# A change to a kernel

A Trainium2 kernel in raw Bass. Each change is traced through the code before it is run; then its result is given, and at the end why.

## The inputs

From the reference program:

~~~python
kernel_name = 'mk_decoder_postln_d1_seqx_r8_4ce92a'
~~~

The reference program's inputs, by name, type and shape:

~~~text
x: float32 [16, 64, 256]
ctx_512: float32 [16, 64, 64]
L0_attn_slope_rate: float32 [16, 1, 1]
L0_attn_w_qkv: float32 [256, 6144]
L0_attn_w_gate: float32 [256, 2048]
L0_attn_w_out: float32 [2048, 256]
L0_attn_rms_weight: float32 [2048]
L0_xattn_Wc: float32 [256, 256]
L0_xattn_bc: float32 [256]
L0_ffn_Wg: float32 [8, 256]
L0_ffn_w1: float32 [8, 704, 256]
L0_ffn_w3: float32 [8, 704, 256]
L0_ffn_w2: float32 [8, 256, 704]
~~~

## The kernel

This version passes the check below. Parts that the changes do not touch are left out, as marked.

~~~python
from contextlib import ExitStack
import concourse.bass as bass
import concourse.mybir as mybir
from concourse.alu_op_type import AluOpType as ALU
ACT = mybir.ActivationFunctionType
F32 = mybir.dt.float32
F32R = mybir.dt.float32r
I32 = mybir.dt.int32
U32 = mybir.dt.uint32
AX_X = mybir.AxisListType.X
P = 128
BATCHES, SEQ, HID = 16, 64, 256
T = BATCHES * SEQ
KT = HID // P
TT = T // P
H, D = 16, 128
HALF = 512
TH = HALF // P
PAIRS = H // 2
STEPS = 2 * H
GROUPS, HD = 4, 16
XH = GROUPS * 4
CTX = GROUPS * HD
VW = 2 * HD + 2
ROWS = 32
NR = P // ROWS
E, INTER = 8, 704
ITILES = -(-INTER // P)
HB = INTER // 2
ITAIL = INTER - (ITILES - 1) * P
# ... lines 31 to 36 left out
def decoder_layer(nc, d):
    with ExitStack() as ctx:
        def sb(name, shape, dt=F32):
            return ctx.enter_context(nc.sbuf_tensor(name, shape, dt))
        def psum(name):
            return ctx.enter_context(nc.psum_tensor(name, [P, 512], F32))
        def sem(name):
            return ctx.enter_context(nc.semaphore(name))
        acc = sb("acc", [P, TT, HID])
        rms_w = sb("rms_w", [P, H])
        slope = sb("slope", [P, H])
        ident = sb("ident", [P, P])
        ones = sb("ones", [P, P])
# ... lines 50 to 55 stand in the diff
        v_all = sb("v_all", [P, BATCHES, GROUPS, VW])
        wc = sb("wc", [P, KT, HID])
        wg = sb("wg", [P, KT, E])
        bc = sb("bc", [P, HID])
        st1 = sb("st1", [P, TT, 6])
        mv1 = sb("mv1", [P, TT, 2])
        rs1 = sb("rs1", [P, TT])
        z2 = [sb(f"z2_{i}", [P, HID]) for i in range(2)]
        st2 = sb("st2", [P, TT, 6])
        mv2 = sb("mv2", [P, TT, 2])
        rs2 = sb("rs2", [P, TT])
        x1T = [sb(f"x1T_{i}", [P, KT, P]) for i in range(2)]
        prob = [sb(f"prob{i}", [P, XH, SEQ]) for i in range(2)]
        pmax = sb("pmax", [P, XH])
        prec = sb("prec", [P, XH])
        probT = [sb(f"probT{i}", [P, 4, P]) for i in range(2)]
        xo = sb("xo", [P, HID])
        xoT = sb("xoT", [P, KT, P])
        x2T = sb("x2T", [P, KT, P])
        ms = sb("ms", [P, TT])
# ... lines 76 to 89 stand in the diff
        lower = sb("lower", [P, TT])
        upper = sb("upper", [P, TT])
        ratio = sb("ratio", [P, TT])
        w_best = [sb(f"w_best{i}", [P, TT]) for i in range(2)]
        w_part = sb("w_part", [P, 4, TT])
        weight = [sb(f"weight{i}", [P, TT]) for i in range(2)]
        counts = sb("counts", [P, E])
# ... lines 97 to 121 left out
        def early(name, shape, dt=F32):
            return region.enter_context(nc.sbuf_tensor(name, shape, dt))
# ... lines 124 to 163 left out
        sc_all = ctx.enter_context(nc.psum_tensor("ps_qkgv", [P, NR, 512], F32))
        ps_q, ps_k, ps_g, ps_v = (sc_all[:, r, :] for r in range(NR))
        ps_s, ps_o, ps_y0, ps_y1 = (psum(n) for n in ("ps_s", "ps_o", "ps_y0", "ps_y1"))
# ... lines 167 to 192 left out
        s_ya = [sem(f"y{i}_added") for i in range(2)]
        s_out = sem("out_stored")
        s_const, s_cm = sem("constants_made"), sem("constants_filled")
        s_zt, s_xz, s_rc = sem("zero_tile"), sem("x_sorted_zeroed"), sem("routing_constants")
        s_xr = sem("x_rows_loaded")
        s_kz, s_vz = sem("k_zeroed"), sem("v_zeroed")
# ... lines 199 to 207 stand in the diff
        s_pr = sem("sum_inverse")
# ... lines 209 to 217 stand in the diff
        s_seen = sem("stores_seen")
        s_row, s_tab = sem("row_table"), sem("tile_tables")
        s_w13, s_w2 = sem("w13_loaded"), sem("w2_loaded")
        s_xt = [sem(f"tile_loaded{i}") for i in range(2)]
# ... lines 222 to 228 left out
        s_ga = [[sem(f"gathered{k}_{t}") for t in range(TT)] for k in range(2)]
        s_c1, s_c2, s_c3, s_c4 = sem("added_first"), sem("added_second"), sem("bn3"), sem("mv3")
        s_e3, s_r3, s_x3 = sem("eps3"), sem("rstd3"), sem("x3_ready")
        ps_sc = [sc_all[:, r, :] for r in range(NR)]
# ... lines 233 to 239 stand in the diff
            last = eng.value_load(steps[0:1, 0:1], min_val=MIN_TILES - 6, max_val=MAX_TILES - 5) + 3
            even = eng.value_load(steps[0:1, 1:2], min_val=0, max_val=1)
            stage(-1, 1, False, True, False)
            stage(0, 0, True, True, False)
# ... lines 244 to 261 left out
        def _(sp):
# ... lines 263 to 282 left out
            for hh in range(2):
                sp.dma_start(ctx_rows[hh * SEQ:(hh + 1) * SEQ, :, :],
                             d["ctx"].rearrange("(b t) d -> t b d", t=SEQ)).then_inc(s_cl, 16)
            sp.wait_ge(s_zt, 1)
            sp.dma_start(sq_acc[:, :].rearrange("p (c n) -> p c n", n=HID),
                         zero[:, None, :].to_broadcast([P, T // HID, HID])).then_inc(s_zero, 16)
            sp.dma_start(acc[:, :, :], zero[:, None, :].to_broadcast([P, TT, HID])).then_inc(s_zero, 16)
            sp.dma_start(k_all[:, :, :, :].rearrange("p b f n -> p b (f n)"),
                         zero[:, None, :].to_broadcast([P, BATCHES, 2 * P])).then_inc(s_kz, 16)
            v_flat = v_all[:, :, :, :].rearrange("p b g n -> p (b g n)")
            sp.dma_start(v_flat.rearrange("p (c n) -> p c n", n=P),
                         zero[:, None, 0:P].to_broadcast([P, BATCHES * GROUPS * VW // P, P])).then_inc(s_vz, 16)
            with sp.Fori(1, PAIRS) as i:
                load_pair(i, False)
            sp.dma_start(x_rows[:, :, :], d["x"].rearrange("(t p) n -> p t n", p=P)).then_inc(s_xr, 16)
# ... lines 298 to 337 left out
        def _(act):
            act.dma_start(slope[:, :], d["slope"].to_broadcast([P, H])).then_inc(s_slope, 16)
            act.wait_ge(s_arg, 1)
            nc.scalar.activation(decay[:, :, :], decay[:, :, :], ACT.Exp, scale=-1.0).then_inc(s_exp, 1)
            act.wait_ge(s_wa[0], 16)
            nc.scalar.activation(wa_h[0][:, :, :, :], wa_raw[0][:, :, :, :], ACT.Copy).then_inc(s_ah, 1)
# ... lines 344 to 353 left out
            def high(s):
                a, c = s // 2, s % 2
                nc.scalar.activation(go_h[a][:, c * HALF:(c + 1) * HALF], go[s % 2][:, :], ACT.Copy).then_inc(s_gh, 1)
            def step(it, s, first):
# ... lines 358 to 369 left out
                if not (first and s == 0):
# ... lines 371 to 373 left out
                    nc.scalar.activation(o_sq[1 - par][:, :], ps_o[:, :], ACT.Square).then_inc(s_sq, 1)
                    high((s - 1) % 4)
                act.wait_ge(s_pg, n + 1)
                nc.scalar.activation(tg[par][:, :], ps_g[:, :], ACT.Tanh, scale=0.5).then_inc(s_g, 1)
# ... lines 378 to 381 left out
            for hh in range(2):
                rows = slice(hh * SEQ, (hh + 1) * SEQ)
                nc.scalar.activation(v_all[rows, :, :, hh * HD:(hh + 1) * HD],
                                     ctx_rows[rows, :, :].rearrange("p b (g d) -> p b g d", g=GROUPS),
                                     ACT.Copy).then_inc(s_va, 1)
            with act.Fori(1, PAIRS) as it:
# ... lines 388 to 391 left out
            nc.scalar.activation(o_sq[(STEPS - 1) % 2][:, :], ps_o[:, :], ACT.Square).then_inc(s_sq, 1)
            high(3)
            def exponentials(q, f):
                act.wait_ge(s_sub, 2 * q + f + 1)
                heads = prob[q % 2][:, f * XH // 2:(f + 1) * XH // 2, :]
# ... lines 397 to 403 stand in the diff
                        act.wait_ge(s_sc, p + 2)
                    nc.scalar.activation(x1T[(p + 3) % 2][:, :, :].rearrange("p k t -> p (k t)"),
                                         ps_o[:, 0:HID], ACT.Copy, scale=HD ** -0.5).then_inc(s_x1T, 1)
                if has(p - 1):
                    act.wait_ge(s_x2t, p)
                    if p >= 2:
# ... lines 410 to 432 stand in the diff
            def row_at(i):
                return act.value_load(one(row, i), min_val=0, max_val=E * T - P)
            first_rows = [row_at(i) for i in range(2)]
            act.wait_ge(s_scat, 2 * TT * 16)
# ... lines 437 to 473 left out
        def _(pool):
            nc.gpsimd.iota(dist[:, :], pattern=[[1, P]], base=0, channel_multiplier=-1,
                           allow_small_or_imprecise_dtypes=True).then_inc(s_dist, 1)
            nc.gpsimd.memset(visible[:, :], 1.0).then_inc(s_vis, 1)
            pool.wait_ge(s_vis, 1)
            nc.gpsimd.affine_select(out=visible[:, :], in_=visible[:, :], compare_op=ALU.is_ge, fill=0.0,
                                    base=0, pattern=[[1, P]], channel_multiplier=-1).then_inc(s_vis, 1)
            pool.wait_ge(s_vis, 2)
            nc.gpsimd.memset(visible[0:SEQ, SEQ:P], 0.0).then_inc(s_vis, 1)
            pool.wait_ge(s_dist, 1)
            pool.wait_ge(s_vis, 3)
            nc.gpsimd.tensor_tensor(dist[:, :], dist[:, :], visible[:, :], ALU.mult).then_inc(s_dist, 1)
            nc.gpsimd.memset(zero[:, :], 0.0).then_inc(s_zt, 1)
            nc.gpsimd.iota(numbers[:, :], pattern=[[1, TABLE]], base=0, channel_multiplier=0,
# ... lines 488 to 494 stand in the diff
            nc.gpsimd.memset(eps_ln[:, :], EPS_LN).then_inc(s_const, 1)
            pool.wait_ge(s_cm, 2)
            nc.gpsimd.affine_select(out=ident[:, :], in_=ident[:, :], compare_op=ALU.not_equal, fill=1.0,
                                    base=0, pattern=[[-1, P]], channel_multiplier=1).then_inc(s_const, 1)
            nc.gpsimd.affine_select(out=before[:, :], in_=ones[:, :], compare_op=ALU.is_gt, fill=0.0,
                                    base=0, pattern=[[1, P]], channel_multiplier=-1).then_inc(s_const, 1)
            pool.wait_ge(s_vz, 16)
            for hh in range(2):
                nc.gpsimd.memset(v_all[hh * SEQ:(hh + 1) * SEQ, :, :, 2 * HD + hh:2 * HD + hh + 1], 1.0
# ... lines 504 to 506 left out
            def add_squares(n, s):
                c = s % 2
                half = sq_acc[:, c * HALF:(c + 1) * HALF]
# ... lines 510 to 512 left out
                nc.gpsimd.tensor_tensor(half, half, o_sq[s % 2][:, :], ALU.add).then_inc(s_sqa, 1)
            for s in range(4):
                add_squares(s, s)
            with pool.Fori(1, PAIRS) as it:
                for s in range(4):
                    add_squares(4 * it + s, s)
            def inv_root(out, var, eps_ready, done, count, eps):
                if eps is not None:
                    nc.gpsimd.tensor_tensor(var, var, eps, ALU.add).then_inc(eps_ready, 1)
                    pool.wait_ge(eps_ready, count)
                nc.gpsimd.tensor_tensor(out, var, mhalf[:, 0:out.shape[1]], ALU.pow).then_inc(done, 1)
            pool.wait_ge(s_const, 4)
            pool.wait_ge(s_ms, 1)
            for ts in (slice(0, 1), slice(1, TT)):
# ... lines 527 to 542 stand in the diff
                for k in range(2):
# ... lines 544 to 565 stand in the diff
                                        ).then_inc(s_ga[k][t], 16)
            def stored(counts, nth):
                n = [pool.value_load(counts[0:1, par:par + 1], min_val=0, max_val=16 * MAX_TILES)
# ... lines 569 to 571 left out
                nc.gpsimd.tensor_tensor(seen[:, nth - 1:nth], ones[:, 0:1], ones[:, 0:1], ALU.add).then_inc(s_seen, 1)
                pool.wait_ge(s_seen, nth)
            pool.wait_ge(s_tab, 1)
            nc.gpsimd.tensor_tensor(seen[:, 0:1], ones[:, 0:1], ones[:, 0:1], ALU.add).then_inc(s_seen, 1)
            pool.wait_ge(s_ordered, 1)
# ... lines 577 to 582 left out
            for half in range(2):
                ts = slice(half * TT // 2, (half + 1) * TT // 2)
                pool.wait_ge(s_c4, (half + 1) * TT // 2)
                inv_root(rs3[:, ts], mv3[:, ts, 1], s_e3, s_r3, half + 1, eps_ln[:, :].to_broadcast([P, TT // 2]))
        @block.vector
        def _(dve):
# ... lines 589 to 591 left out
            nc.vector.tensor_tensor(decay[:, :, :], dist[:, None, :].to_broadcast([P, H, P]),
                                    slope[:, :, None].to_broadcast([P, H, P]), ALU.mult).then_inc(s_arg, 1)
            def split_x(c, base):
# ... lines 595 to 597 left out
                dve.wait_ge(s_hi, base)
                nc.vector.tensor_tensor(xl[:, :, toks], x_raw[:, :, toks], xh[:, :, toks],
                                        ALU.subtract).then_inc(s_xs[c], 1)
            def split_a(i, a, base):
                dve.wait_ge(s_wa[a], 16 * i + 16)
                nc.vector.tensor_copy(wa_h[a][:, :, :, :], wa_raw[a][:, :, :, :]).then_inc(s_hi, 1)
                dve.wait_ge(s_hi, base)
                nc.vector.tensor_tensor(wa_l[a][:, :, :, :], wa_raw[a][:, :, :, :], wa_h[a][:, :, :, :],
                                        ALU.subtract).then_inc(s_wasp[a], 1)
            def split_v(i, base):
# ... lines 608 to 610 left out
                dve.wait_ge(s_hi, base)
                nc.vector.tensor_tensor(wv_l[:, :, :], raw, wv_h[:, :, :], ALU.subtract).then_inc(s_wvsp, 1)
            split_x(0, 1)
            dve.wait_ge(s_ah, 1)
            nc.vector.tensor_tensor(wa_l[0][:, :, :, :], wa_raw[0][:, :, :, :], wa_h[0][:, :, :, :],
                                    ALU.subtract).then_inc(s_wasp[0], 1)
            dve.wait_ge(s_ah, 2)
            nc.vector.tensor_tensor(wv_l[:, :, :], wv_raw[:, :, :, :].rearrange("p k a e -> p k (a e)"),
                                    wv_h[:, :, :], ALU.subtract).then_inc(s_wvsp, 1)
            split_x(1, 2)
            dve.wait_ge(s_exp, 1)
            nc.vector.tensor_tensor(decay[:, :, :], decay[:, :, :],
                                    visible[:, None, :].to_broadcast([P, H, P]), ALU.mult).then_inc(s_decay, 1)
# ... lines 624 to 670 left out
            def scale_out(it):
                dve.wait_ge(s_wo, 16 * it + 16)
                for a in range(2):
                    r = rms_w[:, 2 * it + a:2 * it + a + 1] if isinstance(it, int) \
                        else rms_w[:, bass.ds(2 * it + a, 1)]
                    ins = nc.vector.tensor_scalar(wo_s[:, a, :], wo_raw[:, a, :], r, 0.5, ALU.mult, ALU.mult)
                ins.then_inc(s_wos, 1)
# ... lines 678 to 680 left out
                nc.vector.tensor_tensor(wo_l[:, :, :], wo_s[:, :, :], wo_h[:, :, :], ALU.subtract).then_inc(s_wosp, 1)
# ... lines 682 to 702 left out
            add_out(PAIRS - 1, 0)
            dve.wait_ge(s_pms, 1)
            nc.vector.tensor_scalar(ms[:, :], ps_q[:, 0:TT], 1.0 / (H * D), EPS_RMS, ALU.mult, ALU.add
                                    ).then_inc(s_ms, 1)
            add_out(PAIRS - 1, 1)
            dve.wait_ge(s_xr, 16)
            dve.wait_ge(s_va, 2)
            dve.wait_ge(s_kl, 16 * 16)
            dve.wait_ge(s_rms, 1)
            for b in range(2):
# ... lines 713 to 734 stand in the diff
                    if p >= 1:
                        dve.wait_ge(s_xo, p)
                    nc.vector.reciprocal(prec[:, :].rearrange("p (j h) -> p j h", h=2), got[:, :, 2 * HD:VW]
                                         ).then_inc(s_pr, 1)
                    dve.wait_ge(s_pr, p + 1)
                    if p >= 1:
                        dve.wait_ge(s_xot, p)
                    tt(xo[:, :].rearrange("p (j h d) -> p j h d", h=2, d=HD),
# ... lines 743 to 754 stand in the diff
                    for f in range(2):
                        tt(prob[q % 2][:, 8 * f:8 * f + 8, :].rearrange("p (r h) t -> p r h t", r=NR),
                           sc_all[:, :, f * P:(f + 1) * P].rearrange("p r (h t) -> p r h t", h=2),
                           pmax[:, :].rearrange("p (r f h) -> p r f h", r=NR, f=2)[:, :, f, :, None]
                           .to_broadcast([P, NR, 2, SEQ]), ALU.subtract).then_inc(s_sub, 1)
                if has(p + 4):
# ... lines 761 to 763 left out
                    nc.vector.scalar_tensor_tensor(out=acc[:, q, :], in0=acc[:, q, :], scalar=rms_r[:, q:q + 1],
                                                   in1=x_rows[:, q, :], op0=ALU.mult, op1=ALU.add).then_inc(s_z1, 1)
                    dve.wait_ge(s_z1, q + 1)
# ... lines 767 to 797 stand in the diff
                ins.then_inc(s_r, 1)
                dve.wait_ge(s_r, made[0])
# ... lines 800 to 806 stand in the diff
            table_step(tred(tiles_of[:, :], more[:, :, :], AX_X, ALU.add))
            src = tiles_of
            for i, hop in enumerate((1, 2, 4)):
                dst = run[i % 2]
                nc.vector.tensor_copy(dst[:, 0:hop], src[:, 0:hop])
                table_step(tt(dst[:, hop:], src[:, hop:], src[:, 0:E - hop], ALU.add))
                src = dst
            end = src
            table_step(tt(past[:, :, :], end[:, None, 0:E - 1].to_broadcast([P, NT, E - 1]),
                          numbers[:, :, None].to_broadcast([P, NT, E - 1]), ALU.is_le))
            table_step(ts1(skip[:, :], tiles_of[:, 0:E - 1], -float(P), float(T), ALU.mult, ALU.add))
# ... lines 818 to 827 left out
            ts1(steps[:, 1:2], parity_f[:, :], 1.0, None, ALU.add).then_inc(s_row, 1)
            table_step(tred(expert[:, :], past[:, :, :], AX_X, ALU.add))
            table_step(ts1(wrap[:, :], expert[:, :], float(SLOTS), -float(SLOTS), ALU.is_ge, ALU.mult))
            tt(place[:, :], expert[:, :], wrap[:, :], ALU.add)
            ts1(need[:, :], expert[:, :], 16.0, 16.0, ALU.mult, ALU.add)
            nc.vector.tensor_copy(which[:, :], expert[:, :])
            table_step(ts1(halves_of[:, 1, :], numbers[:, 0:MIN_TILES], 2.0, end[:, E - 2:E - 1],
                           ALU.mult, ALU.is_lt))
            table_step(tred(pairs_f[:, 1:2], halves_of[:, 1, :], AX_X, ALU.add))
            ts1(stores_lo[:, 0:1], pairs_f[:, 1:2], 16.0, None, ALU.mult)
            tt(w_part[:, 0, 0:1], end[:, E - 2:E - 1], pairs_f[:, 1:2], ALU.subtract)
            table_step(tt(w_part[:, 1, 0:1], end[:, E - 1:E], pairs_f[:, 0:1], ALU.subtract))
            ts1(stores_lo[:, 1:2], w_part[:, 0, 0:1], 16.0, None, ALU.mult)
# ... lines 841 to 855 stand in the diff
            weight_step(ts1(w_best[0][:, :], ratio[:, :], 1.0, None, ALU.add))
            weight_step(nc.vector.reciprocal(w_best[0][:, :], w_best[0][:, :]))
            weight_step(tt(w_best[1][:, :], w_best[0][:, :], ratio[:, :], ALU.mult))
            tt(w_part[:, 0, :], w_best[0][:, :], lower[:, :], ALU.mult)
            tt(w_part[:, 1, :], w_best[1][:, :], upper[:, :], ALU.mult)
            tt(w_part[:, 2, :], w_best[0][:, :], upper[:, :], ALU.mult)
            weight_step(tt(w_part[:, 3, :], w_best[1][:, :], lower[:, :], ALU.mult))
            tt(weight[0][:, :], w_part[:, 0, :], w_part[:, 1, :], ALU.add)
            weight_step(tt(weight[1][:, :], w_part[:, 2, :], w_part[:, 3, :], ALU.add))
            nc.vector.memset(counts[:, :], 0.0).then_inc(s_h[1], 1)
            def expert_stage(i, par, h, t, y):
                if h:
                    for c in range(2):
# ... lines 869 to 871 left out
                        tt(hid[:, c * HB:(c + 1) * HB], act_h[:, c * HB:(c + 1) * HB],
                           sc_all[:, 2 * c + 1, 0:HB], ALU.mult).then_inc(s_hm[c], 1)
                if y:
# ... lines 875 to 877 left out
                    nc.vector.tensor_copy(y_rows[1 - par][:, :], ps_x[:, 0:HID]).then_inc(s_yr, 1)
                if h:
# ... lines 880 to 883 left out
                    nc.vector.tensor_copy(hidT[par][0:ITAIL, 5, :], ps_o[0:ITAIL, P:2 * P]).then_inc(s_hT[1], 1)
            expert_steps(dve, expert_stage)
            for t in range(TT):
                dve.wait_ge(s_ga[0][t], 16)
                nc.vector.scalar_tensor_tensor(out=acc[:, t, :], in0=y_got[0][:, t, :], scalar=weight[0][:, t:t + 1],
                                               in1=x2[:, t, :], op0=ALU.mult, op1=ALU.add).then_inc(s_c1, 1)
            for t in range(TT):
                dve.wait_ge(s_ga[1][t], 16)
                dve.wait_ge(s_c1, t + 1)
                nc.vector.scalar_tensor_tensor(out=acc[:, t, :], in0=y_got[1][:, t, :], scalar=weight[1][:, t:t + 1],
                                               in1=acc[:, t, :], op0=ALU.mult, op1=ALU.add).then_inc(s_c2, 1)
                dve.wait_ge(s_c2, t + 1)
                nc.vector.bn_stats(st3[:, t, :], acc[:, t, :]).then_inc(s_c3, 1)
                dve.wait_ge(s_c3, t + 1)
                nc.vector.bn_aggr(mv3[:, t, :], st3[:, t, :]).then_inc(s_c4, 1)
            for half in range(2):
                dve.wait_ge(s_r3, half + 1)
                for u in range(half * TT // 2, (half + 1) * TT // 2):
                    ts1(acc[:, u, :], acc[:, u, :], mv3[:, u, 0:1], rs3[:, u:u + 1],
                        ALU.subtract, ALU.mult).then_inc(s_x3, 1)
        @block.tensor
        def _(pe):
            mm = nc.tensor.matmul
            def keep_busy(n, out, by, moving):
                for _ in range(n):
                    mm(out, by, moving, start=True, stop=True)
            def project(bank, a, which, c, done, first=False):
# ... lines 911 to 914 left out
                for i, (w, x, k) in enumerate(passes):
# ... lines 916 to 923 left out
                    ins = mm(bank[:, :], w[:, k, which, :], x[:, k, toks],
                             start=(i == 0), stop=(i == len(passes) - 1))
                ins.then_inc(done, 1)
            def values(n_v, c, part):
# ... lines 928 to 930 left out
                for j in range(2):
                    t0 = c * HALF + (2 * part + j) * P
                    for i, (x, w, k) in enumerate(passes):
                        ins = mm(ps_v[:, 2 * j * D:2 * (j + 1) * D], x[:, k, t0:t0 + P], w[:, k, :],
                                 start=(i == 0), stop=(i == len(passes) - 1))
                ins.then_inc(s_pv, 1)
            def scores(m, par):
# ... lines 938 to 941 left out
                for j in range(TH):
                    t = slice(j * P, (j + 1) * P)
                    ins = mm(ps_s[:, t], kT[par][:, t], qT[par][:, t], start=True, stop=True)
                ins.then_inc(s_s, 1)
            def attend(m, s, it_of):
# ... lines 947 to 951 left out
                for j in range(TH):
                    t = slice(j * P, (j + 1) * P)
                    ins = mm(ps_o[:, t], v_sb[c][:, j, a, :], pT[s % 2][:, t], start=True, stop=True)
                ins.then_inc(s_o, 1)
            def out_product(i, c):
                pe.wait_ge(s_gl, 4 * i + 3 + c)
                pe.wait_ge(s_wosp, i + 1)
                for b in range(2):
                    if not (isinstance(i, int) and i == 0 and c == 0):
                        pe.wait_ge(s_ya[b], 2 * i + c)
                    for t in range(2):
# ... lines 963 to 965 left out
                        for n, (g, w, a) in enumerate(passes):
                            ins = mm(ps_y[b][:, t * HID:(t + 1) * HID], g[:, t0:t0 + P], w[:, a, :],
                                     start=(n == 0), stop=(n == len(passes) - 1))
                    ins.then_inc(s_y[b], 1)
# ... lines 970 to 1009 left out
            keep_busy(6, ps_q[:, 0:HID], ones[:, :], wc[:, 0, :])
            pe.wait_ge(s_sqa, STEPS)
            for t in range(TT):
                ins = mm(ps_q[:, t:t + 1], sq_acc[:, t * P:(t + 1) * P], ones[:, 0:1], start=True, stop=True)
            ins.then_inc(s_pms, 1)
            out_product(PAIRS - 1, 1)
            pe.wait_ge(s_sq, STEPS)
            pe.wait_ge(s_ya[0], 2 * PAIRS)
            keep_busy(4, ps_s[:, 0:HID], ones[:, :], wc[:, 0, :])
            def turn(bank, src, done, n=KT):
                for k in range(n):
# ... lines 1021 to 1039 stand in the diff
                    if q == 0:
                        pe.wait_ge(s_ms, 1)
                    else:
                        pe.wait_ge(s_sub, 2 * q)
                    for f in range(2):
                        for b in range(2):
                            for r in range(NR):
                                rows = slice(r * ROWS, (r + 1) * ROWS)
                                cols = slice(b * SEQ, (b + 1) * SEQ)
# ... lines 1049 to 1116 stand in the diff
                return (pe.value_load(one(need, i), min_val=16, max_val=16 * E),
                        pe.value_load(one(place, i), min_val=0, max_val=SLOTS - 1))
            first_weights = weights_of(0)
            def expert_stage(i, par, h, t, y):
                nxt = 1 - par
                if h:
# ... lines 1123 to 1125 left out
                    for c in range(2):
                        if later(i, 1):
                            pe.wait_ge(s_hm[c], i)
                        for g in range(2):
                            for k in range(KT):
                                col = g * INTER + c * HB
                                ins = mm(sc_all[:, 2 * c + g, 0:HB], xtT[par][:, k, :],
                                         w13[:, bass.ds(at, 1), k, col:col + HB].rearrange("p a n -> p (a n)"),
                                         start=(k == 0), stop=(k == KT - 1))
                        ins.then_inc(s_h[c], 1)
# ... lines 1136 to 1140 left out
                if y:
# ... lines 1142 to 1148 left out
                    for k in range(ITILES):
                        rows = P if k < ITILES - 1 else ITAIL
                        ins = mm(ps_x[:, 0:HID], hidT[nxt][0:rows, k, :],
                                 w2[0:rows, bass.ds(at1, 1), k, :].rearrange("p a n -> p (a n)"),
                                 start=(k == 0), stop=(k == ITILES - 1))
                    ins.then_inc(s_yd, 1)
                if h:
# ... lines 1156 to 1160 left out
                    for k in range(ITILES):
                        rows = P if k < ITILES - 1 else ITAIL
                        bank, col = (ps_s, k) if k < 4 else (ps_o, k - 4)
                        ins = nc.tensor.transpose(bank[0:rows, col * P:(col + 1) * P], hid[:, k * P:k * P + rows],
                                                  ident[:, :])
                    ins.then_inc(s_ht, 1)
# ... lines 1167 to 1204 left out
~~~

## The check

Each version is built for the chip and then run in the instruction-level simulator with its race detector on. The run must end, and the outputs must be finite and agree with the reference within bounds. A version can fail by a data race, a semaphore race, a deadlock, NaN or inf, wrong values, a read of memory that it has not written, or a refusal by the build. The simulator fills memory that was never written with NaN and refuses most reads of bytes that still belong to an earlier tile. The race detector takes semaphore waits and drains, with what follows from them, as order. Queue order serves between TensorE's matmuls and transposes, except in the row-tile case below; on another engine it does not order a compute instruction's write after an earlier compute instruction's read, whatever the distance. It also counts as data races, when nothing orders them, two engines on one PSUM bank and 32-partition quadrant, reads included; two matmuls from different row tiles of one tiling mode into one bank and quadrant; and two Pool instructions in which different Q7 cores both read or both write the same 16 partitions, the cores being counted from each operand's start partition. A wait on an engine's compute instruction covers its earlier compute instructions. Most reads of SBUF or PSUM bytes last written under another tensor's name are refused, padding included.

## Change 1, to the kernel above

~~~diff
--- before.py
+++ after.py
@@ -50,6 +50,8 @@
         before = sb("before", [P, P])
         mhalf = sb("mhalf", [P, TT])
         eps_ln = sb("eps_ln", [P, 1])
+        off1 = sb("off1", [P, TT])
+        off2 = sb("off2", [P, TT])
         x_rows = sb("x_rows", [P, TT, HID])
         x2 = sb("x2", [P, TT, HID])
         k_all = sb("k_all", [P, BATCHES, 2, P])
@@ -76,14 +78,12 @@
         zero = sb("zero", [P, HID])
         numbers = sb("numbers", [P, TABLE])
         base = sb("base", [P, E])
-        logit = sb("logit", [P, TT, E])
         best = sb("best", [P, TT, E])
         best_at = sb("best_at", [P, TT, E], U32)
         chosen = sb("chosen", [P, TT, 2])
         pick = sb("pick", [P, TT, 2, E])
-        both = sb("both", [P, TT, E])
-        sofar = sb("sofar", [P, TT + 1, E])
-        pos = sb("pos", [P, TT, E])
+        sofar = sb("sofar", [P, TT + 1, 2, E])
+        slot_f = sb("slot_f", [P, TT, 2])
         pos_of = sb("pos_of", [P, TT, 2, E])
         slot_of = sb("slot_of", [P, TT, 2], U32)
         slot = [sb(f"slot{i}", [P, TT], U32) for i in range(2)]
@@ -199,9 +199,9 @@
         s_kl, s_cl, s_wl = sem("k_loaded"), sem("ctx_loaded"), sem("cross_weights_loaded")
         s_va = sem("v_arranged")
         s_pms, s_ms, s_rms = sem("squares_summed"), sem("mean_square"), sem("rms_ready")
-        s_z1, s_b1, s_m1, s_e1, s_r1 = sem("z1"), sem("bn1"), sem("mv1"), sem("eps1"), sem("rstd1")
+        s_z1, s_b1, s_m1, s_e1, s_r1 = sem("z1"), sem("bn1"), sem("mv1"), sem("eps_and_root1"), sem("off1_ready")
         s_x1, s_x1b = sem("x1_ready"), sem("x1_plus_bias")
-        s_z2, s_b2, s_m2, s_e2, s_r2 = sem("z2"), sem("bn2"), sem("mv2"), sem("eps2"), sem("rstd2")
+        s_z2, s_b2, s_m2, s_e2, s_r2 = sem("z2"), sem("bn2"), sem("mv2"), sem("eps_and_root2"), sem("off2_ready")
         s_x2 = sem("x2_ready")
         s_x1t, s_x1T = sem("x1_turned"), sem("x1T_ready")
         s_sc, s_mx, s_sub, s_pe = sem("cross_scores"), sem("row_max"), sem("max_off"), sem("exp_done")
@@ -209,9 +209,9 @@
         s_pt, s_pT = [sem(f"prob_turned{i}") for i in range(2)], [sem(f"probT_ready{i}") for i in range(2)]
         s_pvx, s_xo = sem("cross_values"), sem("xo_ready")
         s_xot, s_xoT, s_wcd = sem("xo_turned"), sem("xoT_ready"), sem("wc_done")
-        s_x2t, s_x2T, s_rt, s_lg = sem("x2_turned"), sem("x2T_ready"), sem("router_done"), sem("logits_ready")
+        s_x2t, s_x2T, s_rt = sem("x2_turned"), sem("x2T_ready"), sem("router_done")
         s_sort, s_at, s_ch, s_pk2 = sem("logits_sorted"), sem("places_found"), sem("choice_numbers"), sem("choice_made")
-        s_both, s_cnt, s_pos, s_po2 = sem("choices_added"), sem("rows_counted"), sem("position_ready"), sem("slots_found")
+        s_both, s_cnt, s_pos = sem("choices_added"), sem("rows_counted"), sem("slot_found")
         s_slots, s_scat, s_ordered = sem("slots_ready"), sem("rows_scattered"), sem("slots_ordered")
         s_tot, s_r, s_w = sem("totals_counted"), sem("table_step"), sem("weight_step")
         s_dif, s_rexp = sem("logit_difference"), sem("ratio_ready")
@@ -233,7 +233,7 @@
         ps_pt = [ps_s, ps_o]
         ps_x1, ps_x = ps_y0, ps_y1
         block = ctx.enter_context(nc.Block())
-        CROSS_STEPS = range(-4, TT + 2)
+        CROSS_STEPS = range(-4, TT + 3)
         def has(p):
             return 0 <= p < TT
         def expert_steps(eng, stage):
@@ -397,7 +397,36 @@
                 ins = nc.scalar.activation(heads, heads, ACT.Exp)
                 if f == 1:
                     ins.then_inc(s_pe, 1)
+            def prob_copy(q, b):
+                act.wait_ge(s_pt[b], q + 1)
+                if q >= 1:
+                    act.wait_ge(s_pvx, q)
+                nc.scalar.activation(probT[b][:, :, :].rearrange("p j t -> p (j t)"),
+                                     ps_pt[b][:, :], ACT.Copy).then_inc(s_pT[b], 1)
             for p in CROSS_STEPS:
+                if has(p + 1):
+                    prob_copy(p + 1, 0)
+                if has(p):
+                    act.wait_ge(s_xot, p + 1)
+                    if p >= 1:
+                        act.wait_ge(s_wcd, p)
+                    nc.scalar.activation(xoT[:, :, :].rearrange("p k t -> p (k t)"),
+                                         ps_x[:, 0:HID], ACT.Copy).then_inc(s_xoT, 1)
+                if has(p + 1):
+                    prob_copy(p + 1, 1)
+                if has(p + 3):
+                    q = p + 3
+                    act.wait_ge(s_r1, q + 1)
+                    nc.scalar.activation(x_rows[:, q, :], acc[:, q, :], ACT.Identity, bias=off1[:, q:q + 1],
+                                         scale=rs1[:, q:q + 1]).then_inc(s_x1, 1)
+                if has(p - 1):
+                    q = p - 1
+                    act.wait_ge(s_r2, q + 1)
+                    nc.scalar.activation(x2[:, q, :], z2[q % 2][:, :], ACT.Identity, bias=off2[:, q:q + 1],
+                                         scale=rs2[:, q:q + 1]).then_inc(s_x2, 1)
+                if has(p + 2):
+                    for f in range(2):
+                        exponentials(p + 2, f)
                 if has(p + 3):
                     act.wait_ge(s_x1t, p + 4)
                     if p + 2 >= 1:
@@ -410,23 +439,6 @@
                         act.wait_ge(s_rt, p - 1)
                     nc.scalar.activation(x2T[:, :, :].rearrange("p k t -> p (k t)"),
                                          ps_s[:, 0:HID], ACT.Copy).then_inc(s_x2T, 1)
-                if has(p):
-                    act.wait_ge(s_xot, p + 1)
-                    if p >= 1:
-                        act.wait_ge(s_wcd, p)
-                    nc.scalar.activation(xoT[:, :, :].rearrange("p k t -> p (k t)"),
-                                         ps_x[:, 0:HID], ACT.Copy).then_inc(s_xoT, 1)
-                if has(p + 2):
-                    exponentials(p + 2, 0)
-                if has(p + 1):
-                    for b in range(2):
-                        act.wait_ge(s_pt[b], p + 2)
-                        if p >= 0:
-                            act.wait_ge(s_pvx, p + 1)
-                        nc.scalar.activation(probT[b][:, :, :].rearrange("p j t -> p (j t)"),
-                                             ps_pt[b][:, :], ACT.Copy).then_inc(s_pT[b], 1)
-                if has(p + 2):
-                    exponentials(p + 2, 1)
             act.wait_ge(s_row, 1)
             def load_tile(r, par):
                 act.dma_start(xt_rows[par][:, :], x_sorted[bass.ds(r, P), :]).then_inc(s_xt[par], 16)
@@ -488,7 +500,9 @@
                            allow_small_or_imprecise_dtypes=True).then_inc(s_rc, 1)
             nc.gpsimd.iota(base[:, :], pattern=[[T, E]], base=0, channel_multiplier=0,
                            allow_small_or_imprecise_dtypes=True).then_inc(s_rc, 1)
-            nc.gpsimd.memset(sofar[:, 0, :], 0.0).then_inc(s_rc, 1)
+            nc.gpsimd.memset(sofar[:, 0, 1, :], 0.0).then_inc(s_rc, 1)
+            nc.gpsimd.iota(sofar[:, 0, 0, :], pattern=[[T // P, E]], base=0, channel_multiplier=0,
+                           allow_small_or_imprecise_dtypes=True).then_inc(s_rc, 1)
             nc.gpsimd.memset(ident[:, :], 0.0).then_inc(s_cm, 1)
             nc.gpsimd.memset(ones[:, :], 1.0).then_inc(s_cm, 1)
             nc.gpsimd.memset(mhalf[:, :], -0.5).then_inc(s_const, 1)
@@ -527,16 +541,8 @@
                 inv_root(rms_r[:, ts], ms[:, ts], None, s_rms, 1, None)
             pool.wait_ge(s_wl, 48)
             def scatter(q):
-                pool.wait_ge(s_pos, q + 1)
-                nc.gpsimd.tensor_tensor(pos_of[:, q, :, :], pick[:, q, :, :],
-                                        pos[:, q, None, :].to_broadcast([P, 2, E]), ALU.mult
-                                        ).then_inc(s_po2, 1)
-                for n, half in enumerate((4, 2, 1)):
-                    pool.wait_ge(s_po2, 4 * q + n + 1)
-                    nc.gpsimd.tensor_tensor(pos_of[:, q, :, 0:half], pos_of[:, q, :, 0:half],
-                                            pos_of[:, q, :, half:2 * half], ALU.add).then_inc(s_po2, 1)
-                pool.wait_ge(s_po2, 4 * q + 4)
-                nc.gpsimd.tensor_copy(slot_of[:, q, :], pos_of[:, q, :, 0]).then_inc(s_slots, 1)
+                pool.wait_ge(s_pos, 2 * q + 2)
+                nc.gpsimd.tensor_copy(slot_of[:, q, :], slot_f[:, q, :]).then_inc(s_slots, 1)
                 pool.wait_ge(s_slots, q + 1)
                 if q == 0:
                     pool.wait_ge(s_xz, 32)
@@ -544,22 +550,26 @@
                     pool.indirect_dma_start(
                         out=x_sorted, out_offset=bass.IndirectOffsetOnAxis(ap=slot_of[:, q, k:k + 1], axis=0),
                         in_=x2[:, q, :], in_offset=None).then_inc(s_scat, 16)
+            def root_and_offset(q, mv, rs, off, eps_and_root, done):
+                inv_root(rs[:, q:q + 1], mv[:, q, 1:2], eps_and_root, eps_and_root, 2 * q + 1, eps_ln[:, :])
+                pool.wait_ge(eps_and_root, 2 * q + 2)
+                nc.gpsimd.tensor_scalar(off[:, q:q + 1], mv[:, q, 0:1], rs[:, q:q + 1], -1.0, ALU.mult, ALU.mult
+                                        ).then_inc(done, 1)
             for p in CROSS_STEPS:
                 if has(p + 3):
                     q = p + 3
                     pool.wait_ge(s_x1, q + 1)
                     nc.gpsimd.tensor_tensor(acc[:, q, :], x_rows[:, q, :], bc[:, :], ALU.add).then_inc(s_x1b, 1)
-                if p == TT - 1:
-                    scatter(p - 2)
+                if has(p - 3) and p < TT:
+                    scatter(p - 3)
                 if has(p + 4):
-                    q = p + 4
-                    pool.wait_ge(s_m1, q + 1)
-                    inv_root(rs1[:, q:q + 1], mv1[:, q, 1:2], s_e1, s_r1, q + 1, eps_ln[:, :])
+                    pool.wait_ge(s_m1, p + 5)
+                    root_and_offset(p + 4, mv1, rs1, off1, s_e1, s_r1)
                 if has(p):
                     pool.wait_ge(s_m2, p + 1)
-                    inv_root(rs2[:, p:p + 1], mv2[:, p, 1:2], s_e2, s_r2, p + 1, eps_ln[:, :])
-                if has(p - 2) and p != TT - 1:
-                    scatter(p - 2)
+                    root_and_offset(p, mv2, rs2, off2, s_e2, s_r2)
+                if has(p - 3) and p >= TT:
+                    scatter(p - 3)
             def gather(k, t):
                 pool.indirect_dma_start(out=y_got[k][:, t, :], out_offset=None, in_=y_sorted,
                                         in_offset=bass.IndirectOffsetOnAxis(ap=slot[k][:, t:t + 1], axis=0)
@@ -713,22 +723,6 @@
                 dve.wait_ge(s_ya[b], 2 * PAIRS)
             tt, tred = nc.vector.tensor_tensor, nc.vector.tensor_reduce
             for p in CROSS_STEPS:
-                if has(p + 3):
-                    q = p + 3
-                    dve.wait_ge(s_r1, q + 1)
-                    nc.vector.tensor_scalar(x_rows[:, q, :], acc[:, q, :], mv1[:, q, 0:1], rs1[:, q:q + 1],
-                                            ALU.subtract, ALU.mult).then_inc(s_x1, 1)
-                if has(p + 2):
-                    q = p + 2
-                    dve.wait_ge(s_sc, q + 1)
-                    tred(pmax[:, :].rearrange("p (r c) -> p r c", r=NR),
-                         sc_all[:, :, 0:2 * P].rearrange("p r (c t) -> p r c t", t=SEQ), AX_X, ALU.max
-                         ).then_inc(s_mx, 1)
-                if has(p - 1):
-                    q = p - 1
-                    dve.wait_ge(s_r2, q + 1)
-                    nc.vector.tensor_scalar(x2[:, q, :], z2[q % 2][:, :], mv2[:, q, 0:1], rs2[:, q:q + 1],
-                                            ALU.subtract, ALU.mult).then_inc(s_x2, 1)
                 if has(p):
                     dve.wait_ge(s_pvx, p + 1)
                     got = ps_x[:, 0:XH // 2 * VW].rearrange("p (j c) -> p j c", c=VW)
@@ -743,12 +737,21 @@
                        got[:, :, 0:2 * HD].rearrange("p j (h d) -> p j h d", h=2),
                        prec[:, :].rearrange("p (j h) -> p j h", h=2)[:, :, :, None]
                        .to_broadcast([P, XH // 2, 2, HD]), ALU.mult).then_inc(s_xo, 1)
-                if has(p - 2):
-                    q = p - 2
+                if has(p - 3):
+                    q = p - 3
                     dve.wait_ge(s_cnt, q + 1)
-                    tt(pos[:, q, :], ps_x1[:, E:2 * E], base[:, :], ALU.add).then_inc(s_pos, 1)
+                    for k in range(2):
+                        nc.vector.tensor_tensor_reduce(out=pos_of[:, q, k, :], in0=ps_x1[:, E:2 * E],
+                                                       in1=pick[:, q, k, :], scale=1.0, scalar=0.0, op0=ALU.mult,
+                                                       op1=ALU.add, accum_out=slot_f[:, q, k:k + 1]).then_inc(s_pos, 1)
                 if has(p + 2):
                     q = p + 2
+                    dve.wait_ge(s_sc, q + 1)
+                    if q >= 1:
+                        dve.wait_ge(s_sub, 2 * q)
+                    tred(pmax[:, :].rearrange("p (r c) -> p r c", r=NR),
+                         sc_all[:, :, 0:2 * P].rearrange("p r (c t) -> p r c t", t=SEQ), AX_X, ALU.max
+                         ).then_inc(s_mx, 1)
                     dve.wait_ge(s_mx, q + 1)
                     if q >= 2:
                         dve.wait_ge(s_pt[1], q - 1)
@@ -767,31 +770,27 @@
                     nc.vector.bn_stats(st1[:, q, :], acc[:, q, :]).then_inc(s_b1, 1)
                     dve.wait_ge(s_b1, q + 1)
                     nc.vector.bn_aggr(mv1[:, q, :], st1[:, q, :]).then_inc(s_m1, 1)
+                if has(p - 2):
+                    q = p - 2
+                    dve.wait_ge(s_rt, q + 1)
+                    nc.vector.max(best[:, q, :], ps_x1[:, 0:E]).then_inc(s_sort, 1)
+                    dve.wait_ge(s_sort, q + 1)
+                    nc.vector.max_index(best_at[:, q, :], best[:, q, :], ps_x1[:, 0:E]).then_inc(s_at, 1)
+                    dve.wait_ge(s_at, q + 1)
+                    tt(pick[:, q, :, :], numbers[:, None, 0:E].to_broadcast([P, 2, E]),
+                       best_at[:, q, 0:2, None].to_broadcast([P, 2, E]), ALU.is_equal).then_inc(s_pk2, 1)
+                    dve.wait_ge(s_pk2, q + 1)
+                    tt(sofar[:, q + 1, :, :], sofar[:, q, :, :], pick[:, q, :, :], ALU.add).then_inc(s_both, 1)
                 if has(p):
                     dve.wait_ge(s_wcd, p + 1)
                     dve.wait_ge(s_x1b, p + 1)
+                    if p >= 2:
+                        dve.wait_ge(s_x2, p - 1)
                     tt(z2[p % 2][:, :], ps_x[:, 0:HID], acc[:, p, :], ALU.add).then_inc(s_z2, 1)
                     dve.wait_ge(s_z2, p + 1)
                     nc.vector.bn_stats(st2[:, p, :], z2[p % 2][:, :]).then_inc(s_b2, 1)
                     dve.wait_ge(s_b2, p + 1)
                     nc.vector.bn_aggr(mv2[:, p, :], st2[:, p, :]).then_inc(s_m2, 1)
-                if has(p - 1):
-                    q = p - 1
-                    dve.wait_ge(s_rt, q + 1)
-                    nc.vector.tensor_copy(logit[:, q, :], ps_x1[:, 0:E]).then_inc(s_lg, 1)
-                    dve.wait_ge(s_lg, q + 1)
-                    nc.vector.max(best[:, q, :], logit[:, q, :]).then_inc(s_sort, 1)
-                    dve.wait_ge(s_sort, q + 1)
-                    nc.vector.max_index(best_at[:, q, :], best[:, q, :], logit[:, q, :]).then_inc(s_at, 1)
-                    dve.wait_ge(s_at, q + 1)
-                    nc.vector.tensor_copy(chosen[:, q, :], best_at[:, q, 0:2]).then_inc(s_ch, 1)
-                    dve.wait_ge(s_ch, q + 1)
-                    tt(pick[:, q, :, :], numbers[:, None, 0:E].to_broadcast([P, 2, E]),
-                       chosen[:, q, :, None].to_broadcast([P, 2, E]), ALU.is_equal).then_inc(s_pk2, 1)
-                    dve.wait_ge(s_pk2, q + 1)
-                    tt(both[:, q, :], pick[:, q, 0, :], pick[:, q, 1, :], ALU.add).then_inc(s_both, 1)
-                    dve.wait_ge(s_both, 2 * q + 1)
-                    tt(sofar[:, q + 1, :], sofar[:, q, :], both[:, q, :], ALU.add).then_inc(s_both, 1)
             made = [0]
             def table_step(ins):
                 made[0] += 1
@@ -800,7 +799,7 @@
             ts1 = nc.vector.tensor_scalar
             NT = TABLE
             dve.wait_ge(s_tot, 1)
-            table_step(nc.vector.tensor_copy(counts[:, :], ps_s[:, 0:E]))
+            table_step(tt(counts[:, :], ps_s[:, 0:E], base[:, :], ALU.subtract))
             table_step(ts1(counts[:, :], counts[:, :], 1.0 / P, None, ALU.mult))
             table_step(tt(more[:, :, :], counts[:, :, None].to_broadcast([P, E, TT]),
                           numbers[:, None, 0:TT].to_broadcast([P, E, TT]), ALU.is_gt))
@@ -841,15 +840,17 @@
             ts1(stores_all[:, 0:1], pairs_f[:, 0:1], 16.0, None, ALU.mult)
             ts1(stores_all[:, 1:2], w_part[:, 1, 0:1], 16.0, None, ALU.mult)
             ts1(free_at[:, :], end[:, :], 1.0, None, ALU.add).then_inc(s_tab, 1)
-            dve.wait_ge(s_po2, 4 * TT)
-            tt(slot[0][:, :], pos_of[:, :, 0, 0], pos_of[:, :, 1, 0], ALU.min)
-            tt(slot[1][:, :], pos_of[:, :, 0, 0], pos_of[:, :, 1, 0], ALU.max).then_inc(s_ordered, 1)
+            dve.wait_ge(s_pos, 2 * TT)
+            tt(slot[0][:, :], slot_f[:, :, 0], slot_f[:, :, 1], ALU.min)
+            tt(slot[1][:, :], slot_f[:, :, 0], slot_f[:, :, 1], ALU.max).then_inc(s_ordered, 1)
             steps_w = [0]
             def weight_step(ins):
                 steps_w[0] += 1
                 ins.then_inc(s_w, 1)
                 dve.wait_ge(s_w, steps_w[0])
             tt(ratio[:, :], best[:, :, 1], best[:, :, 0], ALU.subtract).then_inc(s_dif, 1)
+            nc.vector.tensor_copy(chosen[:, :, :], best_at[:, :, 0:2]).then_inc(s_ch, 1)
+            dve.wait_ge(s_ch, 1)
             tt(lower[:, :], chosen[:, :, 0], chosen[:, :, 1], ALU.is_lt)
             tt(upper[:, :], chosen[:, :, 0], chosen[:, :, 1], ALU.is_gt)
             dve.wait_ge(s_rexp, 1)
@@ -1021,19 +1022,22 @@
                     ins = nc.tensor.transpose(bank[:, k * P:(k + 1) * P], src(k), ident[:, :])
                 ins.then_inc(done, 1)
             for p in CROSS_STEPS:
+                if p < 0:
+                    if p == CROSS_STEPS[0]:
+                        pe.wait_ge(s_ya[1], 2 * PAIRS)
+                    keep_busy(3, ps_x[:, 0:HID], ones[:, :], wc[:, 0, :])
                 if has(p):
-                    pe.wait_ge(s_pe, p + 1)
                     if p >= 1:
-                        if p >= 2:
-                            pe.wait_ge(s_x2T, p - 1)
-                        pe.wait_ge(s_x1T, min(p + 3, TT))
-                    elif p == 0:
-                        pe.wait_ge(s_x1T, 3)
+                        pe.wait_ge(s_z2, p)
                     for b in range(2):
-                        if p >= 1:
-                            pe.wait_ge(s_pT[b], p)
-                        turn(ps_pt[b], lambda j: prob[p % 2][:, 8 * b + 2 * j:8 * b + 2 * j + 2, :]
-                             .rearrange("p h t -> p (h t)"), s_pt[b], 4)
+                        pe.wait_ge(s_pT[b], p + 1)
+                    for j in range(XH // 2):
+                        f, r = j // NR, j % NR
+                        for b in range(2):
+                            ins = mm(ps_x[b * SEQ:(b + 1) * SEQ, j * VW:(j + 1) * VW],
+                                     probT[f][:, r, b * SEQ:(b + 1) * SEQ],
+                                     v_all[:, 2 * p + b, 2 * f + r // 2, :], start=True, stop=True)
+                    ins.then_inc(s_pvx, 1)
                 if has(p + 2):
                     q = p + 2
                     pe.wait_ge(s_x1T, q + 1)
@@ -1049,68 +1053,68 @@
                                 ins = mm(ps_sc[r][cols, f * P:(f + 1) * P], x1T[q % 2][rows, f, cols],
                                          k_all[rows, 2 * q + b, f, :], start=True, stop=True)
                     ins.then_inc(s_sc, 1)
+                if has(p - 3):
+                    q = p - 3
+                    pe.wait_ge(s_both, q + 1)
+                    pe.wait_ge(s_at, min(q + 1, TT))
+                    if q == TT - 1:
+                        pe.wait_ge(s_x2T, TT)
+                        for k in range(2):
+                            ins = mm(ps_s[:, 0:E], ones[:, :], sofar[:, TT, k, :], start=(k == 0), stop=(k == 1))
+                        ins.then_inc(s_tot, 1)
+                    for n, (of, rows) in enumerate(((ones, sofar), (before, pick))):
+                        for k in range(2):
+                            ins = mm(ps_x1[:, E:2 * E], of[:, :], rows[:, q, k, :], start=(n == 0 and k == 0),
+                                     stop=(n == 1 and k == 1))
+                    ins.then_inc(s_cnt, 1)
+                if has(p + 1):
+                    q = p + 1
+                    pe.wait_ge(s_pe, q + 1)
+                    pe.wait_ge(s_x1T, min(q + 2, TT))
+                    if p >= 2:
+                        pe.wait_ge(s_x2T, p - 1)
+                    for b in range(2):
+                        turn(ps_pt[b], lambda j: prob[q % 2][:, 8 * b + 2 * j:8 * b + 2 * j + 2, :]
+                             .rearrange("p h t -> p (h t)"), s_pt[b], 4)
                 if has(p):
-                    if p >= 1:
-                        pe.wait_ge(s_z2, p)
-                    keep_busy(1, ps_x[:, 0:HID], ones[:, :], wc[:, 0, :])
-                if has(p + 3):
-                    q = p + 3
-                    pe.wait_ge(s_x1, q + 1)
-                    if has(p):
-                        pe.wait_ge(s_pT[1], p + 1)
-                    elif q >= 1:
-                        pe.wait_ge(s_x1T, q)
-                    turn(ps_o, lambda k: x_rows[:, q, k * P:(k + 1) * P], s_x1t)
-                if has(p):
-                    for b in range(2):
-                        pe.wait_ge(s_pT[b], p + 1)
-                    for j in range(XH // 2):
-                        f, r = j // NR, j % NR
-                        for b in range(2):
-                            ins = mm(ps_x[b * SEQ:(b + 1) * SEQ, j * VW:(j + 1) * VW],
-                                     probT[f][:, r, b * SEQ:(b + 1) * SEQ],
-                                     v_all[:, 2 * p + b, 2 * f + r // 2, :], start=True, stop=True)
-                    ins.then_inc(s_pvx, 1)
-                if has(p - 1):
-                    q = p - 1
-                    pe.wait_ge(s_x2, q + 1)
-                    if has(p):
-                        pe.wait_ge(s_pT[0], p + 1)
-                    else:
-                        pe.wait_ge(s_x2T, q)
-                    turn(ps_s, lambda k: x2[:, q, k * P:(k + 1) * P], s_x2t)
+                    pe.wait_ge(s_xo, p + 1)
+                    turn(ps_x, lambda k: xo[:, k * P:(k + 1) * P], s_xot)
                 if has(p - 2):
                     q = p - 2
-                    pe.wait_ge(s_both, 2 * q + 2)
-                    pe.wait_ge(s_lg, q + 1)
-                    if q == TT - 1:
-                        pe.wait_ge(s_x2T, TT)
-                        mm(ps_s[:, 0:E], ones[:, :], sofar[:, TT, :], start=True, stop=True).then_inc(s_tot, 1)
-                    mm(ps_x1[:, E:2 * E], ones[:, :], sofar[:, q, :], start=True, stop=False)
-                    mm(ps_x1[:, E:2 * E], before[:, :], both[:, q, :], start=False, stop=True).then_inc(s_cnt, 1)
-                if has(p):
-                    pe.wait_ge(s_x1T, min(p + 4, TT))
-                    keep_busy(1, ps_o[:, 0:HID], ones[:, :], wc[:, 0, :])
-                if has(p - 1):
-                    q = p - 1
                     pe.wait_ge(s_x2T, q + 1)
                     if q >= 1:
-                        pe.wait_ge(s_pos, q)
+                        pe.wait_ge(s_at, q)
+                    if q >= 1:
+                        pe.wait_ge(s_pos, 2 * q)
                     for k in range(KT):
                         ins = mm(ps_x1[:, 0:E], x2T[:, k, :], wg[:, k, :], start=(k == 0), stop=(k == KT - 1))
                     ins.then_inc(s_rt, 1)
-                if has(p):
-                    pe.wait_ge(s_xo, p + 1)
-                    turn(ps_x, lambda k: xo[:, k * P:(k + 1) * P], s_xot)
-                if has(p):
-                    keep_busy(1, ps_s[:, 0:HID], ones[:, :], wc[:, 0, :])
-                elif has(p + 2):
-                    keep_busy(3, ps_s[:, 0:HID], ones[:, :], wc[:, 0, :])
                 if has(p):
                     pe.wait_ge(s_xoT, p + 1)
                     for k in range(KT):
                         ins = mm(ps_x[:, 0:HID], xoT[:, k, :], wc[:, k, :], start=(k == 0), stop=(k == KT - 1))
                     ins.then_inc(s_wcd, 1)
+                if has(p + 3):
+                    q = p + 3
+                    pe.wait_ge(s_x1, q + 1)
+                    if has(p + 1):
+                        pe.wait_ge(s_pT[1], p + 2)
+                    elif q >= 1:
+                        pe.wait_ge(s_x1T, q)
+                    turn(ps_o, lambda k: x_rows[:, q, k * P:(k + 1) * P], s_x1t)
+                if has(p - 1):
+                    q = p - 1
+                    if not has(p):
+                        pe.wait_ge(s_z2, TT)
+                        keep_busy(8, ps_x[:, 0:HID], ones[:, :], wc[:, 0, :])
+                    pe.wait_ge(s_x2, q + 1)
+                    if has(p + 1):
+                        pe.wait_ge(s_pT[0], p + 2)
+                    else:
+                        pe.wait_ge(s_pT[0], TT)
+                        if q >= 1:
+                            pe.wait_ge(s_x2T, q)
+                    turn(ps_s, lambda k: x2[:, q, k * P:(k + 1) * P], s_x2t)
             keep_busy(14, ps_o[:, 0:HID], ones[:, :], wc[:, 0, :])
             pe.wait_ge(s_tab, 1)
             def weights_of(i):
~~~

### Trace

1. The hunks, in order.
 - New off1 and off2 [P,8]. logit, both and pos go; sofar becomes [P,9,2,8]; slot_f [P,8,2] arrives.
 - Semaphores: s_e1/s_e2 now count eps and root, s_r1/s_r2 the offset; s_lg and s_po2 go. CROSS_STEPS is -4..10.
 - ACT: new order, plus x1 and x2 by Identity with pointer bias and scale.
 - Pool: sofar seed, short scatter at lag 3, root_and_offset.
 - DVE: x1/x2 removed, max moved, tensor_tensor_reduce into slot_f, router work at lag 2 straight from ps_x1, counts minus base, later slot and chosen.
 - PE: reordered; four matmuls per count, two for the total; keep_busy moved.

2. Space. Per partition, 768 bytes go (logit, both, pos). sofar grows by 288, and slot_f and the two offsets add 128. The sum shrinks, so no space total is needed.

3. Does the seed give the right base? The iota gives sofar[:,0,0,e] = 8e in each of 128 partitions, and `ones` sums that to 1024e, which is T·e. The k=1 half is memset 0. Count q is ones·(sofar q,0 + sofar q,1) + before·(pick 0 + pick 1), which is base plus rows before. The total subtracts `base`, leaving plain counts. All values are integers under about 9000, exact in fp32. The seed is written on Pool before s_rms, on which DVE waits, so the first DVE read is ordered; PE's read follows through s_both. s_rc now reaches 4; no wait on it is printed, and only Pool's queue is shown incrementing it, so an old threshold of 3, if there is one, would still be met in order.

4. Root and offset, q=0: add → s_e1 1, wait 1; pow → 2, wait 2; tensor_scalar → s_r1 1. For q=7 the values are 15, 16, 8. The offset is −mean·rs, so acc·rs+off equals the old result up to rounding. The in-place eps add touches column 1, the offset reads column 0. ScalarE takes [P,1] pointer bias and scale, as the Trainium skill's ScalarE page says. x_rows[q] is overwritten by ACT after s_r1, behind s_m1, behind DVE's z1 read of it. Pool rewrites acc[q] only after s_x1 q+1. Both hazards are ordered.

5. z2 has two slots, now read by ACT. DVE writes z2[p%2] after s_x2 p-1, which is x2 of p-2. At p=2 the threshold is 1, at p=7 it is 6. Ordered.

6. Deadlock, middle trip p=3. PE values(3) waits s_pT 4, from ACT trip 2. Scores(5) waits s_x1T 6 (ACT trip 2) and s_sub 10 (DVE trip 2). Count(0) waits s_both 1 and s_at 1 (DVE trip 2). Prob turn(4) waits s_pe 5, s_x1T 6 and s_x2T 2, all ACT trip 2. The xo turn waits DVE's first work of trip 3, which needs only values(3). Router(1) waits s_x2T 2, s_at 1 and s_pos 2; that s_pos comes from DVE trip 3 after count(0), already issued. x1 turn(6) waits s_x1 7 from ACT trip 3, behind s_r1 7 from Pool trip 2, and s_pT[1] 5 from ACT trip 3 after prob turn(4). x2 turn(2) waits s_x2 3, behind s_r2 3, Pool trip 2. Pool trip 3 scatter(0) waits s_pos 2. No back edge appears.

7. First trips. p=-4: DVE z1(0), Pool offset 0. p=-3: ACT x1(0), PE turn(0), x1T(0). p=-2: scores(0) with s_x1T 1; x1 turn(1) waits s_x1T 1; exp(0). p=-1: prob turn(0) waits s_pe 1 and s_x1T 2, both from trip -2; prob_copy(0) then runs in ACT trip -1. Last trips: p=8 has count 5, router 6 and x2 turn 7; p=9 has count 6 and router 7; p=10 has count 7 and total. DVE trip 10 does the last slots, s_pos 16. Every tile is reached.

8. Bank ps_x1 holds both logits and counts, so can PE write while DVE reads? Count(p-3) waits s_at p-2, the last logit read; the previous s_pos pair was waited by router(p-3) in the trip before. Router(p-2) waits s_at p-2 and s_pos 2(p-2), the last pair. At p=10, s_pos 14 was waited at p=9 and s_at is 8. No overlap. A start=True clears only bits of the bank, and no group straddles another: the four count matmuls start once.

9. Banks ps_s and ps_o. Prob turn(p+1) follows x1T(p+2) and x2T(p-2), the last readers. x1 turn follows s_pT[1] p+2, x2 turn follows s_pT[0] p+2. At p=7 the else branch waits s_pT[0] 8 and s_x2T 6; at p=8, s_x2T 7. The total at p=10 waits s_x2T 8. The final keep_busy on ps_o comes after s_pT[1] 8 (values(7)) and s_x1T 8. Closed.

10. Bank ps_x. The early keep_busy waits s_ya[1] 16 once. Values(p) waits s_z2 p; the xo turn waits s_xo, wcd waits s_xoT. At p=8 keep_busy follows s_z2 8. No other engine reads in those windows.

11. Single buffers, and the two slots of prob. pmax: the moved tred waits s_sub 2q. probT: s_pvx q. xoT: s_wcd p. x2T: s_rt p-1, which at ACT trip p names router(p-2), its last reader. prob: s_pt[1] q-1. sc_all: s_sub 2q.

12. Does sofar(q+1) see sofar(q) on DVE now that the s_both wait is gone? The s_pk2 q+1 wait names an instruction issued after the sofar(q) write, and a wait covers earlier ones. That holds for q=1 and q=7 alike.

13. Operands. tensor_tensor_reduce has one PSUM input and pick in SBUF; its [P,1] sum picks one position by the one-hot. max and max_index read eight PSUM columns; VectorE reads PSUM at any dtype. pick compares fp32 with uint32 through a broadcast; the Trainium skill says integer operands convert and are exact below 2^24. Its DVE pages do not say what the builder makes of tensor_tensor_reduce, which remains the uncertainty.

14. Slots. Pool waits s_pos 2q+2, copies to uint32, waits s_slots, scatters x2[q]. x2[q] is ordered by x2→x2t→x2T→rt→pick→cnt→pos. slot waits s_pos 16; chosen is copied whole after all s_at waits and guarded by s_ch 1.

15. Weighing: no unordered access, cycle or wrong count was found. The riskiest new access is PE's rewrite of ps_x1 beside DVE's logit and position reads, closed by the waits on s_at and s_pos. What could still fail is a builder or simulator rule on the new reduce or the mixed-dtype compare. The forecast is a pass.

Verdict before the run: it passes the check (chance of passing: 80 in 100).

### Result

The version passed the check. It also gave the right result on a Trainium2 chip.

## Why change 1 passed

A near version failed with a data race:

~~~text
PsumBankConflict: PSUM bank conflict (core 0): DVE READ(ps_y1) and the earlier PE WRITE(ps_y1) both use PSUM bank 7, partitions 0-31, and nothing orders them: the earlier instruction is PE instruction #1641 and engine DVE is only synchronized with PE instructions through #1632.
Prior Instruction I-2864 :  PE Matmult out=[dt.float32@ps_y1_set:[[512, 128], [1, 256]]] in=[dt.float32@wc_set:[[512, 128], [1, 256]], dt.float32@ones_set:[[128, 128], [1, 128]]] start_tensor_calc=True stop_tensor_calc=True tile_size=(128, 128) tile_position=(0, 0) 
[cut]
~~~

From that version to this one:

~~~diff
--- before.py
+++ after.py
@@ -1024,4 +1024,6 @@
             for p in CROSS_STEPS:
                 if p < 0:
+                    if p == CROSS_STEPS[0]:
+                        pe.wait_ge(s_ya[1], 2 * PAIRS)
                     keep_busy(3, ps_x[:, 0:HID], ones[:, :], wc[:, 0, :])
                 if has(p):
@@ -1083,6 +1085,6 @@
                     if q >= 1:
                         pe.wait_ge(s_at, q)
-                    if q >= 2:
-                        pe.wait_ge(s_pos, 2 * q - 2)
+                    if q >= 1:
+                        pe.wait_ge(s_pos, 2 * q)
                     for k in range(KT):
                         ins = mm(ps_x1[:, 0:E], x2T[:, k, :], wg[:, k, :], start=(k == 0), stop=(k == KT - 1))
~~~

Likely the easiest place to break was the PE filler work on `ps_x`, which is the same bank as `ps_y1` (`ps_x1, ps_x = ps_y0, ps_y1`). Change 1 issues `keep_busy(3, ps_x[:, 0:HID], ...)` from the first trip, p=-4, just after the last output product. Before the loop PE's printed waits reach 16 for `s_ya[0]` but only 15 for `s_ya[1]` (in `out_product(PAIRS - 1, 1)`), so DVE may still be reading `ps_y1` in `add_out(PAIRS - 1, 1)`. The line that holds it is `pe.wait_ge(s_ya[1], 2 * PAIRS)`, that is 16, taken once at `CROSS_STEPS[0]`.

The near version lacked that line. Its message names a DVE read of `ps_y1` against a PE write with `wc` and `ones`, unordered on bank 7. Those operands match `keep_busy`; that the read is the one in `add_out` is likely, its body being left out. The deciding rule, stated by the check and by the Trainium skill's PSUM page: two engines must not use one bank and quadrant unordered.

The second differing line, `pe.wait_ge(s_pos, 2 * q)`, keeps router(q) off `ps_x1` until DVE has read the positions of tile q-1. With `2 * q - 2` that read, issued in the same trip, was uncovered. The message does not name this pair; that fault alone was not run.

The trace in hindsight. Step 10 decided the case: it names the `ps_x` bank and the single `s_ya[1]` wait at 16. Step 8 covers the other line that differs, with `s_pos` at 2(p-2) for router(p-2). No wait on `s_rc` is printed; step 3's order through `s_rms` and `s_both` is printed. Steps 13 and 15 left open whether `tensor_tensor_reduce` and the fp32 against uint32 compare are accepted; the build, the simulator and the chip run settle both. Step 15 ranks `ps_x1` as riskiest, which the near version's second line bears out, though its message names `ps_y1`.

To carry over. When filler matmuls move to another PSUM bank or to an earlier trip, resolve the bank's aliases and find the wait that covers the last read by another engine under the old name. When logits and counts share a bank, check that each PE write waits for the newest read of the other.
